# A change to a kernel

A Trainium2 kernel in raw Bass. Each change is traced through the code before it is run; then its result is given, and at the end why.

## The inputs

From the reference program:

~~~python
kernel_name = 'mk_gnn_ffn_d2_gnn_r16_41ebc5'
~~~

The reference program's inputs, by name, type and shape:

~~~text
x: float32 [6250, 256]
src: int32 [100000]
dst: int32 [100000]
edge_weight: float32 [100000]
L0_gnn_weight_l: float32 [256, 256]
L0_gnn_bias_l: float32 [256]
L0_gnn_weight_r: float32 [256, 256]
L0_gnn_bias_r: float32 [256]
L0_ffn_Wr: float32 [256, 8]
L0_ffn_br: float32 [8]
L0_ffn_W1: float32 [8, 256, 256]
L0_ffn_b1: float32 [8, 256]
L0_ffn_g1: float32 [8, 256]
L0_ffn_be1: float32 [8, 256]
L0_ffn_m1: float32 [8, 256]
L0_ffn_v1: float32 [8, 256]
L0_ffn_W2: float32 [8, 256, 256]
L0_ffn_b2: float32 [8, 256]
L0_ffn_g2: float32 [8, 256]
L0_ffn_be2: float32 [8, 256]
L0_ffn_m2: float32 [8, 256]
L0_ffn_v2: float32 [8, 256]
L0_ffn_Wo: float32 [8, 256, 256]
L0_ffn_bo: float32 [8, 256]
L1_gnn_weight: float32 [256, 256]
L1_gnn_bias: float32 [256]
L1_ffn_router_w: float32 [32, 256]
L1_ffn_router_b: float32 [32]
L1_ffn_W1: float32 [32, 256, 64]
L1_ffn_b1: float32 [32, 64]
L1_ffn_W2: float32 [32, 64, 256]
L1_ffn_b2: float32 [32, 256]
~~~

## The kernel

This version passes the check below. Parts that the changes do not touch are left out, as marked.

~~~python
import itertools
import math
from contextlib import ExitStack
import numpy as np
import concourse.bass as bass
from concourse import mybir
F32 = mybir.dt.float32
F32R = mybir.dt.float32r
BF16 = mybir.dt.bfloat16
I32 = mybir.dt.int32
U32 = mybir.dt.uint32
ALU = mybir.AluOpType
ACT = mybir.ActivationFunctionType
AX = mybir.AxisListType
P = 128
N_NODES = 6250
D = 256
F = D // P
E_EDGES = 100000
EXPERTS0 = 8
EXPERTS1 = 32
HID1 = 64
PAIRS = EXPERTS1 * HID1 // P
# ... lines 24 to 26 left out
W4 = 4 * P
U = 4
# ... lines 29 to 32 left out
TR = EDGE_TILES // GT
REACH = U
GS = 4
# ... lines 36 to 38 left out
HI_ROW, LO_ROW = 32, 64
TABLE_ROWS = ROWS + P
NTILES = ROWS // P
NG = -(-NTILES // GS)
WIDTHS = (1,) + (GS,) * (NG - 1)
FIRST_TILE = tuple(itertools.accumulate(WIDTHS, initial=0))
# ... lines 45 to 61 left out
def build(nc, x, src, dst, wgt, wl, wr, bl, br, gw, gbr, w1, b1, g1, be1, m1, v1,
          w2, b2, g2, be2, m2, v2, wo, bo, lw, lb, rw, rb, mw1, mb1r, mw2, mb2, out):
    ctx = ExitStack()
    with ctx:
# ... lines 66 to 68 left out
        def sem(name):
            taken.append(nc.alloc_semaphore(name))
            return taken[-1]
# ... lines 72 to 81 left out
        ident = sb("ident", [P, P])
# ... lines 83 to 91 left out
        bank = [ctx.enter_context(nc.psum_tensor(f"bank{i}", [P, 512], F32)) for i in range(8)]
# ... lines 93 to 140 left out
        def ln_normalise(s, acc, xn, tiles):
            for k in tiles:
# ... lines 143 to 153 left out
        def ln_transpose(pe, g, s, xn=xn):
            for k in range(GT):
                pe.wait_ge(s.xn, g * GT + k + 1)
                pe.wait_ge(s.xt, g * GT + (k - 1 if k >= 2 else 0))
                for f in range(F):
                    last = nc.tensor.transpose(bank[k % 2][:, f * P:(f + 1) * P],
                                               xn[:, k, f * P:(f + 1) * P], ident[:, :])
# ... lines 161 to 163 left out
        with ExitStack() as c1:
# ... lines 165 to 206 left out
            with ExitStack() as cc, nc.Block() as block:
# ... lines 208 to 225 left out
                lag, same = w0_f, rel_f
# ... lines 227 to 250 left out
                def edge_rows(buf, i):
                    flat = buf[0:TR, :, :].rearrange("r a b -> r (a b)")
                    return flat[:, i * GT * P:(i + 1) * GT * P].rearrange("r (j p) -> r j p", j=GT)
# ... lines 254 to 257 left out
                def _(pool):
                    nc.gpsimd.memset(zeros, 0.0).then_inc(s_zero, 1)
                    nc.gpsimd.memset(ident[:, :], 0.0).then_inc(s_idx, 1)
# ... lines 261 to 264 left out
                    nc.gpsimd.affine_select(out=ident[:, :], in_=ident[:, :], compare_op=ALU.not_equal,
# ... lines 266 to 284 left out
                    first = node_i[:, :].rearrange("p (t j) -> p t j", t=NTILES)
                    nc.gpsimd.iota(first[:, :, 0:REACH], pattern=[[P, NTILES], [0, REACH]], base=-P,
                                   channel_multiplier=0).then_inc(s_const, 1)
                    nc.gpsimd.iota(first[:, :, REACH:], pattern=[[P, NTILES], [0, EDGE_TILES // NTILES - REACH]],
# ... lines 289 to 406 left out
                def _(pe):
                    def turn(i, rows):
                        if i >= 2:
                            pe.wait_ge(s_ecol, i - 1)
                        nc.tensor.transpose(bank[i % 2][:, 0:TR], rows, ident[0:TR, 0:TR]).then_inc(s_etr, 1)
# ... lines 412 to 487 left out
                def _(dve):
# ... lines 489 to 497 left out
                    nc.vector.memset(lag[:, :], 0.0)
# ... lines 499 to 533 left out
                    for j in range(1, CB):
# ... lines 535 to 537 left out
                        nc.vector.tensor_tensor(by_block(lag)[:, :, j:], by_block(lag)[:, :, j:],
# ... lines 539 to 607 left out
                    def ranks(b):
# ... lines 609 to 620 left out
                        nc.vector.tensor_tensor(rank[:, cols], rank[:, cols], lag[:, cols], ALU.add).then_inc(s_rank, 1)
# ... lines 622 to 665 left out
        def edge_block(layer, gather_f, scatter_f, scatter_rows):
# ... lines 667 to 677 left out
            with ExitStack() as c2, nc.Block() as block:
# ... lines 679 to 681 left out
                row = [sb2(f"row{b}", [P, U * P], I32) for b in range(2)]
# ... lines 683 to 699 left out
                def _(sp):
                    with sp.If(sp.value_load(apart[:, :], min_val=0, max_val=1) == 1):
                        sp.wait_ge(s_zero, 1)
                        sp.dma_start(tabs[0][ROWS:TABLE_ROWS, :], zeros[:, 0:D]).then_inc(s_clear, 16)
                        for u in range(1, U):
                            flat = tabs[u].rearrange("(p r) d -> p (r d)", p=P)
                            for c in range(5):
                                sp.dma_start(flat[:, c * 2560:(c + 1) * 2560], zeros[:, :]).then_inc(s_clear, 16)
                        def body(i):
                            for b in range(2):
                                if later(i):
                                    wait_apart(sp, s_count, i * (2 * U) + (b - 1) * U)
                                sp.dma_start(row[b][:, :], scatter_rows[bass.ds((i * 2 + b) * (U * P), U * P)]
# ... lines 713 to 715 left out
                def _(dve):
                    with dve.If(dve.value_load(apart[:, :], min_val=0, max_val=1) == 1):
                        def body(i):
                            for b in range(2):
# ... lines 720 to 723 left out
                                for u in range(U):
                                    col = g * U + u
                                    nc.vector.tensor_scalar(wmat[:, b, u, :], row[b][:, u * P:(u + 1) * P],
# ... lines 727 to 729 left out
                                for u in range(U):
                                    col = g * U + u
                                    nc.vector.scalar_tensor_tensor(
                                        junk[:, u, :], row[b][:, u * P:(u + 1) * P], scatter_f[:, bass.ds(col, 1)],
# ... lines 734 to 751 left out
                def _(pool):
                    with pool.If(pool.value_load(apart[:, :], min_val=0, max_val=1) == 1):
# ... lines 754 to 762 left out
                        def scatter(g, b, u, first=False):
                            pool.wait_ge(s_copy, g * U + u + 1)
                            if not first:
# ... lines 766 to 774 left out
                        for u in range(U):
                            gather(0, 1, u)
                            scatter(0, 0, u, first=True)
# ... lines 778 to 835 left out
        def sum_tables(layer):
            tb = Tables(f"t{layer}")
            s_back = sem(f"t{layer}_back")
            with nc.Block() as block:
                @block.sync
                def _(sp):
                    with sp.If(sp.value_load(apart[:, :], min_val=0, max_val=1) == 1):
                        with sp.Fori(0, GROUPS) as g:
                            def acc_free():
                                wait_apart(sp, s_back, g * 16)
                            tables_load(sp, g, tb, layer, acc_free)
                            wait_apart(sp, tb.used, g * (U - 1) + U - 1)
                            sp.dma_start(node_rows(acc_tab[layer][0], g), acc[:, :, :]).then_inc(s_back, 16)
                        sp.wait_ge(s_back, 16 * GROUPS)
# ... lines 850 to 858 left out
        with ExitStack() as c3, nc.Block() as block:
# ... lines 860 to 918 left out
            stats = sb3("stats", [P, GS, 6])
            stats4 = sb3("stats4", [P, GS, 6])
# ... lines 921 to 924 left out
            xraw, rl = (edge_cols[:, b * F * W4:(b + 1) * F * W4].rearrange("p (f n) -> p f n", f=F) for b in range(2))
            iota_i = xraw[:, 0, 0:2 * P].bitcast(I32)
            xhi = sb3("xhi", [P, F, W4], F32R)
            xlo = sb3("xlo", [P, F, W4], F32R)
            x4 = sb3("x4", [P, F, 2 * P])
            glog = sb3("glog", [P, GS, EXPERTS0])
            gate = sb3("gate", [P, 2, GS, EXPERTS0])
            gm = sb3("gm", [P, GS])
            gateT = sb3("gateT", [EXPERTS0, W4])
            hhi = [sb3(f"hhi{l}", [P, F, W4], F32R) for l in range(2)]
            hlo = [sb3(f"hlo{l}", [P, F, W4], F32R) for l in range(2)]
# ... lines 936 to 943 left out
            def width(g):
                return WIDTHS[g]
            def tile(g, k):
                return FIRST_TILE[g] + k
            READY = [edges_end(tile(g, width(g) - 1)) for g in range(NG)]
            FFN = []
            for g in range(NG):
                FFN.append(max(READY[g] + 5, FFN[-1] + 2 * EXPERTS0 if g else 0))
            STEPS = NG * EXPERTS0
# ... lines 953 to 955 left out
            DONE = [FFN[g] + 2 * EXPERTS0 + 2 for g in range(NG)]
            SLOTS = DONE[-1] + 6
            OUTS = [sum(width(m // EXPERTS0) for m in range(n)) for n in range(STEPS + 1)]
            USES = []
            for g in range(NG):
                pairs = range((width(g) + 1) // 2)
                last = g == NG - 1
# ... lines 963 to 973 left out
            SLOTS = max(SLOTS, USES[-1][0] + 2)
            def pair_width(g, j):
                return min(2, width(g) - 2 * j)
            def node_tiles(s):
                t, r = divmod(s, U)
                pairs = ((t - 1, 0), (t, P)) if r == 0 else ((t, 0), (t + 1, P)) if r == U - 1 else ((t, 0),)
                return [(q, at) for q, at in pairs if 0 <= q < NTILES]
            def tile_bank(t):
                return bank[6 + t % 2][:, 0:D]
            def out_tile(k):
                return bank[4 + k // 2][:, (k % 2) * D:(k % 2) * D + D]
            store = (acc, part, xn)
            def row(g, k):
                return store[g % 3][:, k, :]
            def group_rows(g, a=0, b=None):
                return store[g % 3][:, a:width(g) if b is None else b, :]
# ... lines 990 to 993 left out
            def tile_rows(table, g, a=0, b=None):
                b = width(g) if b is None else b
# ... lines 996 to 1000 left out
            def three(outp, hi_l, lo_l, hi_r, lo_r, first, last):
                nc.tensor.matmul(outp, hi_l, hi_r, start=first, stop=False)
                nc.tensor.matmul(outp, hi_l, lo_r, start=False, stop=False)
                return nc.tensor.matmul(outp, lo_l, hi_r, start=False, stop=last)
# ... lines 1005 to 1016 left out
            def _(sp):
# ... lines 1018 to 1041 left out
                for g in range(NG):
                    wait_apart(sp, s_base, g + 1)
                    sp.dma_start(tile_rows(acc_tab[1][0], g), group_rows(g)).then_inc(s_bst, 16)
                    for j in range((width(g) + 1) // 2):
# ... lines 1046 to 1048 left out
                    if g + 3 < NG:
                        load(g + 3)
                sp.wait_ge(s_bst, 16 * NG)
                sp.wait_ge(s_hst, 16 * HSTORES[NG])
            @block.scalar
            def _(act):
# ... lines 1055 to 1065 left out
                def relus(l, n):
                    g, e = divmod(n, EXPERTS0)
                    w = width(g) * P
# ... lines 1069 to 1076 left out
                    for m in range(F):
                        act.wait_ge(s_mm[l], 2 * n + m + 1)
                        nc.scalar.activation(rl[:, m, 0:w], bank[(i + m) % 3][:, 0:w], ACT.Relu,
# ... lines 1080 to 1084 left out
                def read_bank(i):
# ... lines 1086 to 1092 left out
                    elif what == "gateT":
                        act.wait_ge(s_made, i + 1)
                        n = width(g) * P
# ... lines 1096 to 1106 left out
                for s in range(SLOTS):
# ... lines 1108 to 1113 left out
                    if s + 1 in FFN:
                        g = FFN.index(s + 1)
                        w = width(g) * P
                        act.wait_ge(s_free, USE_NO["turn", g, (width(g) - 1) // 2] + 1)
# ... lines 1118 to 1120 left out
                    if s - 1 in READY:
                        g = READY.index(s - 1)
                        t, w = tile(g, 0), width(g)
                        act.wait_ge(s_var, t + w)
                        nc.scalar.activation(scale[:, t:t + w], var[:, t:t + w], ACT.Sqrt).then_inc(s_sd, 1)
                    if s - 6 in READY:
                        g = READY.index(s - 6)
                        act.wait_ge(s_gate, 5 * g + 2)
                        nc.scalar.activation(gate[:, g % 2, 0:width(g), :], glog[:, 0:width(g), :], ACT.Exp).then_inc(s_gexp, 1)
                    if s - 1 in DONE:
                        g = DONE.index(s - 1)
                        t, w = tile(g, 0), width(g)
# ... lines 1133 to 1144 left out
            def _(pe):
                def edges(s):
                    for t, at in node_tiles(s):
# ... lines 1148 to 1151 left out
                    for u in range(U):
                        for t, at in node_tiles(s):
                            begins = u == 0 and s == max(t * U - 1, 0)
                            ends = u == U - 1 and s + 1 == edges_end(t)
                            lhs = hot[:, s % 2, u, at:at + P]
# ... lines 1157 to 1159 left out
                def layer(l, n):
                    g, e = divmod(n, EXPERTS0)
                    w = width(g) * P
# ... lines 1163 to 1179 left out
                def outputs(n):
# ... lines 1181 to 1186 left out
                    for k in range(width(g)):
                        for f in range(F):
                            last = three(out_tile(k), hhi[1][:, f, k * P:(k + 1) * P], hlo[1][:, f, k * P:(k + 1) * P],
                                         whi[2][:, e, f, :], wlo[2][:, e, f, :], f == 0, f == F - 1)
                    last.then_inc(s_mm[2], 1)
                def make_bank(i):
# ... lines 1193 to 1196 left out
                    if what == "turn":
                        pe.wait_ge(s_xn, tile(g, 2 * j + w))
                        for k in range(w):
                            for f in range(F):
                                last = nc.tensor.transpose(bank[3][:, k * D + f * P:k * D + (f + 1) * P],
                                                           before(2 * j + k)[:, f * P:(f + 1) * P], ident[:, :])
                    elif what == "logit":
                        if g == 0:
                            pe.wait_ge(s_small, 240)
                        for k in range(width(g)):
# ... lines 1207 to 1210 left out
                    elif what == "gateT":
                        pe.wait_ge(s_gate, 5 * g + 5)
                        for k in range(width(g)):
                            last = nc.tensor.transpose(bank[3][0:EXPERTS0, k * P:(k + 1) * P], gate[:, g % 2, k, :],
                                                       ident[:, :])
# ... lines 1216 to 1220 left out
                    elif what == "turn4":
                        pe.wait_ge(s_xn4, tile(g, 2 * j + w))
                        for k in range(w):
                            for f in range(F):
                                last = nc.tensor.transpose(bank[3][:, k * D + f * P:k * D + (f + 1) * P],
                                                           behind(j)[:, k, f * P:(f + 1) * P], ident[:, :])
# ... lines 1227 to 1232 left out
                for s in range(SLOTS):
# ... lines 1234 to 1244 left out
            def _(dve):
# ... lines 1246 to 1259 left out
                def lower_half(l, n):
                    w = width(n // EXPERTS0) * P
# ... lines 1262 to 1264 left out
                def bias_done(g, s):
                    done = [USE_NO["bias", g, j] + 1 for j in range((width(g) + 1) // 2) if READY[g] + 9 + j < s]
                    return max(done, default=0)
                def add_out(n, s):
# ... lines 1269 to 1275 left out
                    for k in range(width(g)):
                        nc.vector.scalar_tensor_tensor(row(g, k), out_tile(k), gate[:, g % 2, k, e:e + 1], row(g, k),
# ... lines 1278 to 1290 left out
                def logits(i):
                    _, _, g, _ = USES[i]
                    w = width(g)
# ... lines 1294 to 1304 left out
                def gates(g):
                    w = width(g)
# ... lines 1307 to 1326 left out
                for s in range(SLOTS):
# ... lines 1328 to 1337 left out
                    if s + 1 in FFN:
                        g = FFN.index(s + 1)
                        w = width(g) * P
# ... lines 1341 to 1343 left out
                    for g in range(NG):
                        for k in range(width(g)):
                            t = tile(g, k)
                            if edges_end(t) == s:
                                dve.wait_ge(s_prod, s)
                                dve.wait_ge(s_accin, g * 16 + 16)
                                nc.vector.tensor_tensor(row(g, k), tile_bank(t), row(g, k), ALU.add).then_inc(s_sum, 1)
                                dve.wait_ge(s_sum, t + 1)
                                nc.vector.bn_stats(stats[:, k, :], row(g, k)).then_inc(s_stats, 1)
# ... lines 1353 to 1356 left out
                    if s - 1 in READY:
                        g = READY.index(s - 1)
                        t, w = tile(g, 0), width(g)
                        dve.wait_ge(s_sd, g + 1)
                        newton(t, w, s_newton, 5 * g)
                        if g:
                            dve.wait_ge(s_made, USE_NO["turn", g - 1, (width(g - 1) - 1) // 2] + 1)
                        for k in range(w):
                            nc.vector.tensor_scalar(before(k), row(g, k), mean[:, t + k, 0:1], scale[:, t + k:t + k + 1],
# ... lines 1366 to 1374 left out
                    if s in DONE:
                        g = DONE.index(s)
                        t, w = tile(g, 0), width(g)
                        dve.wait_ge(s_out, OUTS[(g + 1) * EXPERTS0])
                        for k in range(w):
                            last = nc.vector.bn_stats(stats4[:, k, :], row(g, k))
# ... lines 1381 to 1387 left out
                    if s - 1 in DONE:
                        g = DONE.index(s - 1)
                        t, w = tile(g, 0), width(g)
# ... lines 1391 to 1394 left out
                        for k in range(w):
                            nc.vector.tensor_scalar(behind(k // 2)[:, k % 2, :], row(g, k), mean[:, t + k, 0:1],
# ... lines 1397 to 1437 left out
        with ExitStack() as c4, nc.Block() as block:
# ... lines 1439 to 1443 left out
            s_msg = sem("n1_msg")
            s_hi = sem("n1_hi")
            s_lo = sem("n1_lo")
            s_hot = sem("n1_hot")
            s_prod = sem("n1_prod")
            s_accin = sem("n1_accin")
            s_sum = sem("n1_sum")
            s_stats = sem("n1_stats")
            s_aggr = sem("n1_aggr")
            s_var = sem("n1_var")
            s_sd = sem("n1_sd")
            s_newton = sem("n1_newton")
            s_xn = sem("n1_xn")
            s_tr = sem("n1_tr")
            s_xt = sem("n1_xt")
            s_xsplit = sem("n1_xsplit")
            s_log = sem("n1_log")
            s_pick = sem("n1_pick")
            s_oh = sem("n1_oh")
            s_ohtr = sem("n1_ohtr")
            s_oht = sem("n1_oht")
            s_wt = sem("n1_wt")
            s_wt2 = sem("n1_wt2")
            s_wt3 = sem("n1_wt3")
            s_wup = sem("n1_wup")
            s_wsplit = sem("n1_wsplit")
            s_sel = sem("n1_sel")
            s_selc = sem("n1_selc")
            s_h = sem("n1_h")
            s_r = sem("n1_r")
            s_used = sem("n1_used")
            s_y = sem("n1_y")
            s_st = sem("n1_st")
            lent_to = [0]
            def lent(shape):
                n = math.prod(shape)
                flat = list_cols[:, lent_to[0]:lent_to[0] + n]
                lent_to[0] += n
                return flat if len(shape) == 1 else flat.rearrange("p (a b) -> p a b", b=shape[1])
            w1h = sb4("n1_w1h", [P, F, EXPERTS1 * HID1], F32R)
            w1l = sb4("n1_w1l", [P, F, EXPERTS1 * HID1], F32R)
            w2h = sb4("n1_w2h", [P, PAIRS, D], F32R)
            w2l = sb4("n1_w2l", [P, PAIRS, D], F32R)
            b2h = sb4("n1_b2h", [EXPERTS1, D], F32R)
            b2l = sb4("n1_b2l", [EXPERTS1, D], F32R)
            rws = lent([F, EXPERTS1])
            rbs = lent([EXPERTS1])
            io_i = sb4("n1_io_i", [P, EXPERTS1], I32)
            io_f = sb4("n1_io_f", [P, EXPERTS1])
            stage = sb4("n1_stage", [P, PAIRS * P])
            sel_f = stage[0:LO_ROW + 1, :]
            sel = sb4("n1_sel", [LO_ROW + 1, PAIRS * P], F32R)
            s_b1 = sem("n1_b1")
            s_fill = sem("n1_fill")
            rows = sb4("n1_rows", [P, 3 * GS, D])
            stats = sb4("n1_stats", [P, 2, 6])
            mean = lent([NTILES, 2])
            var = lent([NTILES])
            scale = lent([NTILES])
            nwt = lent([NTILES])
            xnr = lent([D])
            xnt = lent([F, P])
            xnh = sb4("n1_xnh", [P, 2, F, W4], F32R)
            xnl = sb4("n1_xnl", [P, 2, F, W4], F32R)
            ohT = sb4("n1_ohT", [LO_ROW + 1, 2, W4], F32R)
            lg = sb4("n1_lg", [P, EXPERTS1])
            mx = sb4("n1_mx", [P, 8])
            mi = sb4("n1_mi", [P, 8], U32)
            mf = sb4("n1_mf", [P, 1])
            oh = sb4("n1_oh", [P, 2, EXPERTS1])
# ... lines 1514 to 1519 stand in the diff
            iota_f = lent([2 * P])
            rel_n = rel_f
            s_node = sem("n1_node")
            got = sb4("n1_got", [P, RING, U, D])
            mhi = sb4("n1_mhi", [P, 3, U, D], F32R)
            mlo = sb4("n1_mlo", [P, 2, U, D], F32R)
            hot = sb4("n1_hot", [P, 2, U, 2 * P], F32R)
            CUT = GT * D
            flat = [a[:, :, :].rearrange("p k d -> p (k d)") for a in (acc, part, xn)]
            w1_at = (0, CUT // F, 2 * CUT // F, EXPERTS1 * HID1)
            PIECES = [(w1h[:, :, w1_at[i]:w1_at[i + 1]], w1l[:, :, w1_at[i]:w1_at[i + 1]],
                       flat[i][:, 0:F * (w1_at[i + 1] - w1_at[i])].rearrange("p (f n) -> p f n", f=F),
                       mw1.rearrange("(f p) n -> p f n", p=P)[:, :, w1_at[i]:w1_at[i + 1]]) for i in range(3)]
            w2_rows = ((0, GT), (GT, 2 * GT), (2 * GT, PAIRS))
            for i, (a, b) in enumerate(w2_rows):
                at = W4 if i == 2 else 0
                PIECES.append((w2h[:, a:b, :], w2l[:, a:b, :],
                               flat[i][:, at:at + (b - a) * D].rearrange("p (q d) -> p q d", d=D),
# ... lines 1538 to 1549 stand in the diff
                t, r = divmod(s - lag - U, U)
                return t if r == 0 and 0 <= t < NTILES else None
            def step_at(s):
                return s - FIRST if 0 <= s - FIRST < NG * PAIRS else None
            def width(g):
                return WIDTHS[g]
            def node_tiles(s):
                t, r = divmod(s, U)
                pairs = ((t - 1, 0), (t, P)) if r == 0 else ((t, 0), (t + 1, P)) if r == U - 1 else ((t, 0),)
# ... lines 1559 to 1566 stand in the diff
                g = group_of(t)
                return rows[:, g % 3 * GS + t - FIRST_TILE[g], :]
            def group_slot(t):
                g = group_of(t)
                return g % 2, (t - FIRST_TILE[g]) * P
            @block.gpsimd
            def _(pool):
                nc.gpsimd.iota(iota_i[:, :], pattern=[[1, 2 * P]], base=0, channel_multiplier=0).then_inc(s_node, 1)
                first = node_i[:, :].rearrange("p (t j) -> p t j", t=NTILES)
                nc.gpsimd.iota(first[:, :, 0:REACH], pattern=[[P, NTILES], [0, REACH]], base=-P,
                               channel_multiplier=0).then_inc(s_node, 1)
                nc.gpsimd.iota(first[:, :, REACH:], pattern=[[P, NTILES], [0, EDGE_TILES // NTILES - REACH]],
                               base=0, channel_multiplier=0).then_inc(s_node, 1)
                pool.wait_ge(s_gidx, 1)
                for s in range(EGROUPS):
                    if s == RING:
                        nc.gpsimd.iota(io_i[:, :], pattern=[[1, EXPERTS1]], base=0, channel_multiplier=0).then_inc(s_sel, 1)
                        v = sel_f[0:EXPERTS1, :].rearrange("e (x h) -> e x h", h=HID1)
                        pool.wait_ge(s_fill, 1)
                        nc.gpsimd.affine_select(out=v, in_=v, compare_op=ALU.not_equal, fill=0.0, base=0,
                                                pattern=[[-1, EXPERTS1], [0, HID1]], channel_multiplier=1).then_inc(s_sel, 1)
                    if s >= RING:
                        wait_apart(pool, s_lo, s - RING + 1)
                    for u in range(U):
                        nc.gpsimd.indirect_dma_start(
                            got[:, s % RING, u, :], None, h_tab[1],
                            bass.IndirectOffsetOnAxis(gidx[:, s * U + u:s * U + u + 1], 0),
                            bounds_check=ROWS - 1, oob_is_err=True).then_inc(s_got[s % RING], 16)
            @block.sync
            def _(sp):
                def tile_rows(table, g):
                    return table[FIRST_TILE[g] * P:FIRST_TILE[g + 1] * P, :].rearrange("(k p) d -> p k d", p=P)
                def group_rows(g):
                    return rows[:, g % 3 * GS:g % 3 * GS + width(g), :]
                for g in range(NG + 2):
                    if g < NG:
                        if g:
                            wait_apart(sp, s_accin, g * 16)
                        if g >= 3:
                            wait_apart(sp, s_st, (g - 2) * 16)
                        sp.dma_start(group_rows(g), tile_rows(acc_tab[1][0], g)).then_inc(s_accin, 16)
                    if g == 0:
                        for i in LOAD_ORDER[:4]:
                            sp.dma_start(PIECES[i][2], PIECES[i][3]).then_inc(s_wt, 16)
                        sp.dma_start(b2s[:, :], mb2).then_inc(s_wt, 16)
                        sp.dma_start(rws[:, :, :], rw.rearrange("(f p) e -> p f e", p=P)).then_inc(s_wt, 16)
                        sp.dma_start(rbs[:, :], rb.partition_broadcast(P)).then_inc(s_wt, 16)
                        wait_apart(sp, s_fill, 1)
                        for at in (HI_ROW, LO_ROW):
                            sp.dma_start(sel_f[at:at + 1, :], mb1r).then_inc(s_b1, 16)
                        for i, landed in zip(LOAD_ORDER[4:], (s_wt2, s_wt3)):
                            wait_apart(sp, s_wsplit, LOADED_BEHIND[i])
                            sp.dma_start(PIECES[i][2], PIECES[i][3]).then_inc(landed, 16)
                    if g >= 2:
                        wait_apart(sp, s_y, FIRST_TILE[g - 1])
                        sp.dma_start(tile_rows(out, g - 2), group_rows(g - 2)).then_inc(s_st, 16)
                sp.wait_ge(s_st, 16 * NG)
            @block.scalar
            def _(act):
                def messages(s):
                    act.wait_ge(s_got[s % RING], (s // RING + 1) * (16 * U))
                    for u in range(U):
                        c = s * U + u
                        last = nc.scalar.activation(got[:, s % RING, u, :], got[:, s % RING, u, :], ACT.Copy,
                                                    scale=wgt_f[:, c:c + 1])
                    last.then_inc(s_msg, 1)
                    act.wait_ge(s_msg, s + 1)
                    if s >= 3:
                        act.wait_ge(s_prod, s - 2)
                    nc.scalar.activation(mhi[:, s % 3, :, :], got[:, s % RING, :, :], ACT.Copy).then_inc(s_hi, 1)
                act.wait_ge(s_keep, 1)
# ... lines 1638 to 1643 stand in the diff
                        w = width(g) * P
                        act.wait_ge(s_h, n + 1)
                        if n >= 2:
                            act.wait_ge(s_used, n - 1)
                        nc.scalar.activation(hrh[:, n % 2, 0:w], bank[n % 2][:, 0:w], ACT.Relu).then_inc(s_r, 1)
                    t = tile_at(s, AT_NORM)
                    if t is not None:
                        act.wait_ge(s_var, t + 1)
                        nc.scalar.activation(scale[:, t:t + 1], var[:, t:t + 1], ACT.Sqrt).then_inc(s_sd, 1)
                    t = tile_at(s, AT_TURN + 1)
                    if t is not None:
                        b, at = group_slot(t)
                        act.wait_ge(s_tr, t + 1)
                        act.wait_ge(s_log, t)
                        act.wait_ge(s_xsplit, t)
                        turned = bank[2][:, 0:D].rearrange("p (f n) -> p f n", f=F)
                        nc.scalar.activation(xnt[:, :, :], turned, ACT.Copy).then_inc(s_xt, 1)
                        if group_of(t) >= 2:
                            act.wait_ge(s_h, (group_of(t) - 1) * PAIRS)
                        nc.scalar.activation(xnh[:, b, :, at:at + P], turned, ACT.Copy).then_inc(s_xt, 1)
                    t = tile_at(s, AT_MASK + 1)
                    if t is not None:
                        b, at = group_slot(t)
                        act.wait_ge(s_ohtr, t + 1)
                        if group_of(t) >= 2:
                            act.wait_ge(s_h, (group_of(t) - 1) * PAIRS)
                        nc.scalar.activation(ohT[0:EXPERTS1, b, at:at + P], bank[3][0:EXPERTS1, P:2 * P],
                                             ACT.Copy).then_inc(s_oht, 1)
                    if s + AHEAD < EGROUPS:
                        messages(s + AHEAD)
                    if s in WEIGHT_SLOTS:
                        i = WEIGHT_SLOTS.index(s)
                        if i < 4:
                            act.wait_ge(s_wt, 112)
                        else:
                            act.wait_ge((s_wt2, s_wt3)[i - 4], 16)
                        upper, _, raw, _ = PIECES[LOAD_ORDER[i]]
                        nc.scalar.activation(upper, raw, ACT.Copy).then_inc(s_wup, 1)
            @block.tensor
            def _(pe):
                def edges(s):
                    for t, at in node_tiles(s):
                        if t >= 2 and s == t * U - 1:
                            pe.wait_ge(s_sum, t - 1)
                    pe.wait_ge(s_hot, s + 1)
                    pe.wait_ge(s_lo, s + 1)
                    for u in range(U):
                        for t, at in node_tiles(s):
                            begins = u == 0 and s == max(t * U - 1, 0)
                            ends = u == U - 1 and s + 1 == edges_end(t)
                            lhs = hot[:, s % 2, u, at:at + P]
                            nc.tensor.matmul(tile_bank(t), lhs, mhi[:, s % 3, u, :], start=begins, stop=False)
                            last = nc.tensor.matmul(tile_bank(t), lhs, mlo[:, s % 2, u, :], start=False, stop=ends)
                    last.then_inc(s_prod, 1)
                def hidden(n):
                    g, q = divmod(n, PAIRS)
                    w = width(g) * P
                    if q == 0:
                        pe.wait_ge(s_oht, FIRST_TILE[g + 1])
                        pe.wait_ge(s_xsplit, FIRST_TILE[g + 1])
                    if n >= 2:
                        pe.wait_ge(s_rl, n - 1)
                    to = bank[n % 2][:, 0:w]
                    for f in range(F):
                        hi_w, lo_w = w1h[:, f, q * P:(q + 1) * P], w1l[:, f, q * P:(q + 1) * P]
                        hi_x, lo_x = xnh[:, g % 2, f, 0:w], xnl[:, g % 2, f, 0:w]
                        nc.tensor.matmul(to, hi_w, hi_x, start=(f == 0), stop=False)
                        nc.tensor.matmul(to, hi_w, lo_x, start=False, stop=False)
                        nc.tensor.matmul(to, lo_w, hi_x, start=False, stop=False)
                    nc.tensor.matmul(to, sel[:, q * P:(q + 1) * P], ohT[:, g % 2, 0:w],
# ... lines 1714 to 1737 stand in the diff
                        edges(s)
                    n = step_at(s - OUTPUT)
                    if n is not None:
                        outputs(n)
                    n = step_at(s)
                    if n is not None:
                        if n == 0:
                            pe.wait_ge(s_selc, 7)
                            pe.wait_ge(s_wsplit, 6)
                        hidden(n)
                    t = tile_at(s, AT_TURN)
                    if t is not None:
                        pe.wait_ge(s_xn, t + 1)
                        pe.wait_ge(s_xt, 2 * t)
                        for f in range(F):
                            last = nc.tensor.transpose(bank[2][:, f * P:(f + 1) * P],
                                                       xnr[:, f * P:(f + 1) * P], ident[:, :])
                        last.then_inc(s_tr, 1)
                    t = tile_at(s, AT_LOG)
                    if t is not None:
                        pe.wait_ge(s_wt, 112)
                        pe.wait_ge(s_xt, 2 * t + 1)
                        pe.wait_ge(s_oht, t)
                        for f in range(F):
                            last = nc.tensor.matmul(bank[3][:, 0:EXPERTS1], xnt[:, f, :], rws[:, f, :],
                                                    start=(f == 0), stop=(f == F - 1))
                        last.then_inc(s_log, 1)
                    t = tile_at(s, AT_MASK)
# ... lines 1766 to 1771 stand in the diff
                nc.vector.tensor_scalar(wgt_f[:, :], wgt_f[:, :], keep[:, 0:1], None, ALU.mult).then_inc(s_keep, 1)
                dve.wait_ge(s_node, 3)
                nc.vector.tensor_copy(iota_f[:, :], iota_i[:, :]).then_inc(s_node, 1)
                nc.vector.tensor_tensor(rel_n[:, :], dst_f[:, :], node_i[:, :], ALU.subtract).then_inc(s_node, 1)
                dve.wait_ge(s_node, 5)
                def messages(s):
                    n = 2 * P if s % U in (0, U - 1) else P
                    if s >= 2:
                        dve.wait_ge(s_prod, s - 1)
                    nc.vector.tensor_tensor(hot[:, s % 2, :, 0:n], iota_f[:, 0:n].unsqueeze(1).broadcast_to([P, U, n]),
                                            rel_n[:, s * U:s * U + U].unsqueeze(2).broadcast_to([P, U, n]),
                                            ALU.is_equal).then_inc(s_hot, 1)
                    dve.wait_ge(s_hi, s + 1)
                    nc.vector.tensor_tensor(mlo[:, s % 2, :, :], got[:, s % RING, :, :],
                                            mhi[:, s % 3, :, :].bitcast(F32), ALU.subtract).then_inc(s_lo, 1)
                nc.vector.memset(sel_f[:, :], 0.0).then_inc(s_selc, 1)
                nc.vector.memset(fill[:, :], 0.0).then_inc(s_selc, 1)
                dve.wait_ge(s_selc, 2)
                nc.vector.memset(sel_f[0:EXPERTS1, :], FAR_BELOW).then_inc(s_fill, 1)
                for at in (HI_ROW, LO_ROW):
# ... lines 1792 to 1804 stand in the diff
                    if n is not None:
                        w = width(n // PAIRS) * P
                        dve.wait_ge(s_r, n + 1)
                        if n >= 2:
                            dve.wait_ge(s_used, n - 1)
                        nc.vector.scalar_tensor_tensor(hrl[:, n % 2, 0:w], bank[n % 2][:, 0:w], 0.0,
                                                       hrh[:, n % 2, 0:w].bitcast(F32),
                                                       ALU.max, ALU.subtract).then_inc(s_rl, 1)
                    t = tile_at(s, AT_SUM)
                    if t is not None:
                        dve.wait_ge(s_prod, edges_end(t))
                        dve.wait_ge(s_accin, group_of(t) * 16 + 16)
                        nc.vector.tensor_tensor(row(t), tile_bank(t), row(t), ALU.add).then_inc(s_sum, 1)
                        dve.wait_ge(s_sum, t + 1)
                        nc.vector.bn_stats(stats[:, t % 2, :], row(t)).then_inc(s_stats, 1)
                        dve.wait_ge(s_stats, t + 1)
                        nc.vector.bn_aggr(mean[:, t, :], stats[:, t % 2, :]).then_inc(s_aggr, 1)
                        dve.wait_ge(s_aggr, t + 1)
                        nc.vector.tensor_scalar(var[:, t:t + 1], mean[:, t, 1:2], LN_EPS, None, ALU.add).then_inc(s_var, 1)
                    t = tile_at(s, AT_NORM)
                    if t is not None:
                        r, v, x = scale[:, t:t + 1], var[:, t:t + 1], nwt[:, t:t + 1]
                        dve.wait_ge(s_sd, t + 1)
                        nc.vector.reciprocal(r, r).then_inc(s_newton, 1)
                        dve.wait_ge(s_newton, t * 5 + 1)
                        nc.vector.tensor_tensor(x, r, r, ALU.mult).then_inc(s_newton, 1)
                        dve.wait_ge(s_newton, t * 5 + 2)
                        nc.vector.tensor_tensor(x, x, v, ALU.mult).then_inc(s_newton, 1)
                        dve.wait_ge(s_newton, t * 5 + 3)
                        nc.vector.tensor_scalar(x, x, -0.5, 1.5, ALU.mult, ALU.add).then_inc(s_newton, 1)
                        dve.wait_ge(s_newton, t * 5 + 4)
                        nc.vector.tensor_tensor(r, r, x, ALU.mult).then_inc(s_newton, 1)
                        dve.wait_ge(s_newton, t * 5 + 5)
                        dve.wait_ge(s_tr, t)
                        nc.vector.tensor_scalar(xnr[:, :], row(t), mean[:, t, 0:1], r,
                                                ALU.subtract, ALU.mult).then_inc(s_xn, 1)
                    t = tile_at(s, AT_LOG)
                    if t is not None:
                        b, at = group_slot(t)
                        dve.wait_ge(s_xt, 2 * t + 2)
                        if group_of(t) >= 2:
                            dve.wait_ge(s_h, (group_of(t) - 1) * PAIRS)
                        nc.vector.tensor_tensor(xnl[:, b, :, at:at + P], xnt[:, :, :],
                                                xnh[:, b, :, at:at + P].bitcast(F32), ALU.subtract).then_inc(s_xsplit, 1)
                    t = tile_at(s, AT_PICK)
                    if t is not None:
                        dve.wait_ge(s_wt, 112)
                        dve.wait_ge(s_log, t + 1)
                        nc.vector.tensor_tensor(lg[:, :], bank[3][:, 0:EXPERTS1], rbs[:, :], ALU.add).then_inc(s_pick, 1)
                        wait_apart(dve, s_pick, t * 4 + 1)
                        nc.vector.max(mx[:, :], lg[:, :]).then_inc(s_pick, 1)
                        wait_apart(dve, s_pick, t * 4 + 2)
                        nc.vector.max_index(mi[:, :], mx[:, :], lg[:, :]).then_inc(s_pick, 1)
                        dve.wait_ge(s_pick, t * 4 + 3)
                        nc.vector.tensor_copy(mf[:, :], mi[:, 0:1]).then_inc(s_pick, 1)
                        dve.wait_ge(s_pick, t * 4 + 4)
                        if t >= 2:
                            dve.wait_ge(s_ohtr, t - 1)
                        nc.vector.tensor_scalar(oh[:, t % 2, :], io_f[:, :], mf[:, 0:1], None,
                                                ALU.is_equal).then_inc(s_oh, 1)
                    if s == CONST_SLOT:
                        dve.wait_ge(s_wt, 112)
                        dve.wait_ge(s_b1, 32)
                        dve.wait_ge(s_sel, 2)
                        dve.wait_ge(s_selc, 4)
                        nc.vector.tensor_copy(sel[:, :], sel_f[:, :]).then_inc(s_selc, 1)
                        nc.vector.tensor_copy(io_f[:, :], io_i[:, :])
                        for b in range(2):
                            nc.vector.tensor_copy(ohT[:, b, :], fill[:, :])
                        nc.vector.tensor_copy(b2h[:, :], b2s[:, :]).then_inc(s_selc, 1)
# ... lines 1875 to 1877 left out
                        nc.vector.tensor_tensor(b2l[:, :], b2s[:, :], b2h[:, :].bitcast(F32),
# ... lines 1879 to 1888 left out
def kernel(x, src, dst, edge_weight, L0_gnn_weight_l, L0_gnn_bias_l, L0_gnn_weight_r, L0_gnn_bias_r,
# ... lines 1890 to 1907 left out
    arrays = [
# ... lines 1909 to 1914 left out
        np.asarray(L1_ffn_W1).transpose(1, 0, 2).reshape(D, EXPERTS1 * HID1),
        np.asarray(L1_ffn_b1).reshape(1, EXPERTS1 * HID1),
        np.asarray(L1_ffn_W2).reshape(EXPERTS1 * HID1, D), L1_ffn_b2,
# ... lines 1918 to 1928 left out
~~~

## The check

Each version is built for the chip and then run in the instruction-level simulator with its race detector on. The run must end, and the outputs must be finite and agree with the reference within bounds. A version can fail by a data race, a semaphore race, a deadlock, NaN or inf, wrong values, a read of memory that it has not written, or a refusal by the build. The simulator fills memory that was never written with NaN and refuses most reads of bytes that still belong to an earlier tile. The race detector takes semaphore waits and drains, with what follows from them, as order. Queue order serves between TensorE's matmuls and transposes, except in the row-tile case below; on another engine it does not order a compute instruction's write after an earlier compute instruction's read, whatever the distance. It also counts as data races, when nothing orders them, two engines on one PSUM bank and 32-partition quadrant, reads included; two matmuls from different row tiles of one tiling mode into one bank and quadrant; and two Pool instructions in which different Q7 cores both read or both write the same 16 partitions, the cores being counted from each operand's start partition. A wait on an engine's compute instruction covers its earlier compute instructions. Most reads of SBUF or PSUM bytes last written under another tensor's name are refused, padding included.

## Change 1, to the kernel above

~~~diff
--- before.py
+++ after.py
@@ -1514,6 +1514,8 @@
             hrh = sb4("n1_hrh", [P, 2, W4], F32R)
             hrl = sb4("n1_hrl", [P, 2, W4], F32R)
             s_rl = sem("n1_rl")
+            s_yt = sem("n1_yt")
+            s_back = sem("n1_back")
             gidx = src_f[:, :].bitcast(I32)
             node_i = stage[:, 0:EDGE_TILES].bitcast(I32)
             iota_i = stage[:, EDGE_TILES:EDGE_TILES + 2 * P].bitcast(I32)
@@ -1538,12 +1540,13 @@
                                mw2.rearrange("(q p) d -> p q d", p=P)[:, a:b, :]))
             LOADED_BEHIND = (0, 0, 0, 1, 2, 0)
             LOAD_ORDER = (0, 1, 2, 5, 3, 4)
+            yt = flat[0][:, 0:F * W4].rearrange("p (f n) -> p f n", f=F)
             fill = flat[2][0:LO_ROW + 1, 2 * W4:3 * W4]
             b2s = flat[2][0:EXPERTS1, 3 * W4:3 * W4 + D]
             AT_SUM, AT_NORM, AT_TURN, AT_LOG, AT_PICK, AT_MASK, AT_FFN = 1, 2, 3, 4, 5, 6, 7
             RELU, OUTPUT, AHEAD = 1, 2, 2
             FIRST = WIDTHS[0] * U + AT_FFN
-            SLOTS = FIRST + NG * PAIRS + OUTPUT + 1
+            SLOTS = FIRST + NG * PAIRS + OUTPUT + 3
             def edges_end(t):
                 return min(t * U + U + 1, EGROUPS)
             def tile_at(s, lag):
@@ -1559,8 +1562,20 @@
                 return [(q, at) for q, at in pairs if 0 <= q < NTILES]
             def tile_bank(t):
                 return bank[6 + t % 2][:, 0:D]
-            def out_tile(k):
-                return bank[4 + k // 2][:, (k % 2) * D:(k % 2) * D + D]
+            def out_half(f, w):
+                return bank[4 + f][:, 0:w]
+            def back(t):
+                return bank[2 + t % 2][:, D:2 * D]
+            def done_at(s, lag):
+                n = s - FIRST - OUTPUT - lag
+                return n // PAIRS if 0 <= n < NG * PAIRS and n % PAIRS == PAIRS - 1 else None
+            def back_at(s, lag):
+                tiles = []
+                for pair in range(GS // 2):
+                    g = done_at(s, lag + pair + 1)
+                    if g is not None:
+                        tiles += range(FIRST_TILE[g] + 2 * pair, FIRST_TILE[g] + min(2 * pair + 2, width(g)))
+                return tiles
             def group_of(t):
                 return (t + GS - WIDTHS[0]) // GS
             def row(t):
@@ -1638,6 +1653,14 @@
                 for s in range(AHEAD):
                     messages(s)
                 for s in range(SLOTS):
+                    g = done_at(s, 1)
+                    if g is not None:
+                        w = width(g) * P
+                        act.wait_ge(s_used, (g + 1) * PAIRS)
+                        if g:
+                            act.wait_ge(s_back, FIRST_TILE[g])
+                        for f in range(F):
+                            nc.scalar.activation(yt[:, f, 0:w], out_half(f, w), ACT.Relu).then_inc(s_yt, 1)
                     n = step_at(s - RELU)
                     if n is not None:
                         g, q = divmod(n, PAIRS)
@@ -1714,24 +1737,23 @@
                                      start=False, stop=True).then_inc(s_h, 1)
                 def outputs(n):
                     g, q = divmod(n, PAIRS)
+                    w = width(g) * P
                     if q == 0:
                         if g:
-                            pe.wait_ge(s_y, FIRST_TILE[g])
-                        for k in range(width(g)):
-                            experts = ohT[0:EXPERTS1, g % 2, k * P:(k + 1) * P]
-                            nc.tensor.matmul(out_tile(k), experts, b2h[:, :],
-                                             start=(k % 2 == 0), stop=False, skip_group_check=True)
-                            nc.tensor.matmul(out_tile(k), experts, b2l[:, :],
-                                             start=False, stop=False, skip_group_check=True)
+                            pe.wait_ge(s_yt, F * g)
+                        for f in range(F):
+                            experts = ohT[0:EXPERTS1, g % 2, 0:w]
+                            nc.tensor.matmul(out_half(f, w), b2h[:, f * P:(f + 1) * P], experts,
+                                             start=True, stop=False)
+                            nc.tensor.matmul(out_half(f, w), b2l[:, f * P:(f + 1) * P], experts,
+                                             start=False, stop=False)
                     pe.wait_ge(s_rl, n + 1)
-                    for k in range(width(g)):
-                        hi_r, lo_r = hrh[:, n % 2, k * P:(k + 1) * P], hrl[:, n % 2, k * P:(k + 1) * P]
-                        nc.tensor.matmul(out_tile(k), hi_r, w2h[:, q, :], start=False, stop=False,
-                                         skip_group_check=True)
-                        nc.tensor.matmul(out_tile(k), hi_r, w2l[:, q, :], start=False, stop=False,
-                                         skip_group_check=True)
-                        last = nc.tensor.matmul(out_tile(k), lo_r, w2h[:, q, :], start=False,
-                                                stop=(q == PAIRS - 1), skip_group_check=True)
+                    hi_r, lo_r = hrh[:, n % 2, 0:w], hrl[:, n % 2, 0:w]
+                    for f in range(F):
+                        hi_w, lo_w = w2h[:, q, f * P:(f + 1) * P], w2l[:, q, f * P:(f + 1) * P]
+                        nc.tensor.matmul(out_half(f, w), hi_w, hi_r, start=False, stop=False)
+                        nc.tensor.matmul(out_half(f, w), lo_w, hi_r, start=False, stop=False)
+                        last = nc.tensor.matmul(out_half(f, w), hi_w, lo_r, start=False, stop=(q == PAIRS - 1))
                     last.then_inc(s_used, 1)
                 for s in range(SLOTS):
                     if s < EGROUPS:
@@ -1766,6 +1788,16 @@
                     if t is not None:
                         pe.wait_ge(s_oh, t + 1)
                         nc.tensor.transpose(bank[3][0:EXPERTS1, P:2 * P], oh[:, t % 2, :], ident[:, :]).then_inc(s_ohtr, 1)
+                    for t in back_at(s, 0):
+                        g = group_of(t)
+                        k = t - FIRST_TILE[g]
+                        pe.wait_ge(s_yt, F * g + F)
+                        if t >= 2:
+                            pe.wait_ge(s_y, t - 1)
+                        for f in range(F):
+                            last = nc.tensor.transpose(back(t)[:, f * P:(f + 1) * P], yt[:, f, k * P:(k + 1) * P],
+                                                       ident[:, :])
+                        last.then_inc(s_back, 1)
             @block.vector
             def _(dve):
                 nc.vector.tensor_copy(gidx, src_f[:, :]).then_inc(s_gidx, 1)
@@ -1792,13 +1824,9 @@
                     nc.vector.memset(fill[at:at + 1, :], 1.0).then_inc(s_selc, 1)
                 messages(0)
                 for s in range(SLOTS):
-                    n = step_at(s - OUTPUT - 1)
-                    if n is not None and n % PAIRS == PAIRS - 1:
-                        g = n // PAIRS
-                        dve.wait_ge(s_used, n + 1)
-                        for k in range(width(g)):
-                            at = row(FIRST_TILE[g] + k)
-                            nc.vector.scalar_tensor_tensor(at, out_tile(k), 0.0, at, ALU.max, ALU.add).then_inc(s_y, 1)
+                    for t in back_at(s, 1):
+                        dve.wait_ge(s_back, t + 1)
+                        nc.vector.tensor_tensor(row(t), back(t), row(t), ALU.add).then_inc(s_y, 1)
                     if s + 1 < EGROUPS:
                         messages(s + 1)
                     n = step_at(s - RELU)
~~~

### Trace

1. The hunks in order.
 - Semaphores `s_yt` and `s_back` are added.
 - `yt` becomes a view of `flat[0]` (`acc`), columns 0:1024. `SLOTS` grows by 2.
 - `out_tile` gives way to `out_half(f, w)` in banks 4 and 5, and to `back(t)` in `bank[2 + t % 2][:, D:2 * D]`. `done_at` and `back_at` are added.
 - ACT: a Relu from banks 4/5 into `yt`, waiting on `s_used` and `s_back`, incrementing `s_yt`.
 - PE `outputs`: operands swapped, so features lie on partitions and nodes on columns. The wait on `s_y` becomes one on `s_yt`.
 - PE: a new block of transposes from `yt` into `back(t)`, incrementing `s_back`.
 - DVE: the add into `row(t)` now reads `back(t)`. Its wait is on `s_back`.

2. Constants. 6250 nodes give NTILES = 49 and NG = 13, with WIDTHS = 1, then twelve 4s. PAIRS = 16. FIRST = 4 + 7 = 11. `FIRST_TILE[g]` = 4g - 3 for g >= 1. The views fill = 1024:1536 and b2s = 1536:1792 in `flat[2]` need 1792 columns, so GT = 7. `yt` takes 1024 of `flat[0]`'s 1792 columns, and fits.

3. Does `yt` overwrite weight pieces still being split? Pieces 0 and 3 pass through `flat[0]`. The first `yt` write is at `done_at(s, 1)` for g = 0: s - 14 = 15, so s = 29, behind `act.wait_ge(s_used, 16)`. PE reaches those outputs only after `pe.wait_ge(s_wsplit, 6)`, and a matmul's completion carries that. The bytes are free, and are written before PE reads them under the same tensor, because PE waits `s_yt` at F * g + F.

4. Are the new matmuls legal and right? `out_half` is [128, w], lhsT `b2h[:, f*P:(f+1)*P]` is [32, 128], and rhs `ohT[0:32, ., 0:w]` is [32, w], with w at most 512, one bank. Each f has its own bank, so `start=True` in bank 4 clears no bits of bank 5. Then hi*hi, lo*hi and hi*lo accumulate, as before. Relu before transposition gives the same values. The F32 transposes use `ident`, on partitions 0..127. Operands and arithmetic hold.

5. Can it hang? Group g's last output is at PE slot 28 + 16g. ACT takes `yt` at slot 29 + 16g. PE's `outputs` with q = 0 for g + 1 at slot 29 + 16g waits `s_yt` 2(g+1), which needs only the `s_used` from slot 28. PE transposes back at 29 + 16g (pair 0) and 30 + 16g (pair 1). DVE adds at 30 + 16g and 31 + 16g. The last is 31 + 192 = 223, and SLOTS = 11 + 208 + 2 + 3 = 224, so slots 0..223 include it. PE's `s_y >= t - 1` for pair 1 needs DVE's pair 0, in slot 30, which waits only on earlier PE work. For g = 1 ACT needs `s_back` 1, from slot 29. No cycle.

6. Is `yt` free for group g? ACT waits `s_back >= FIRST_TILE[g]`, hence every transpose of earlier groups. Banks 4/5: the next group waits `s_yt >= F * g`, after both Relu reads. Both close.

7. Banks 2 and 3 now have two uses. Bank 2 columns 0:256 hold the turn: PE writes at s = 7 + 4t, ACT reads twice at s = 8 + 4t. Bank 3 holds logits (PE at 8 + 4t, DVE reads at 9 + 4t) and the mask (PE at 10 + 4t, ACT at 11 + 4t). The Trainium skill's PSUM page says two different engines on one bank and 32-partition quadrant collide even at disjoint columns, so the halves need order.

8. Group 0: back(0) is bank 2, written by PE at slot 29. ACT's second read of the turn for tile 5 is in its slot 28, ahead of the `yt` Relus, and PE's wait on `s_yt` 2 covers it. DVE reads back(0) at the top of slot 30. PE's turn of tile 6 in slot 31 waits `s_xn` 7, incremented later in DVE slot 30. Ordered.

9. Group 1, pair 0, slot 45. `back_at(45, 0)`: `done_at(45, 1)` has n = 31, so g = 1, tiles 1 and 2. back(1) is bank 3, columns 256:512. DVE in slot 45 has AT_PICK tile (45 - 9)/4 = 9 and runs `tensor_tensor(lg, bank[3][:, 0:EXPERTS1], rbs, ALU.add)`, after `s_log` 10 from PE slot 44. Does anything put PE's transpose after this read?
 - For t = 1: `s_yt` >= 4, and no `s_y` wait since t < 2.
 - ACT gave `s_yt` 4 at the start of its slot 45, having waited `s_used` 32 and `s_back` 1. Neither reaches DVE slot 45.
 - `edges(45)` needs `s_hot` and `s_lo` 46, made by `messages(45)` in DVE slot 44.
 - `outputs(32)` needs `s_rl` 33, made at DVE slot 44. `hidden(34)` needs `s_rl` 33 too, and its q = 2 adds no other wait.
 The mask transpose waits `s_oh`, but comes in slot 46, for tile 9. No wait on `s_pick` exists on PE. In the other direction, DVE waits only `s_log` 10, which predates back(1). PE's write and DVE's read of bank 3, all quadrants, are unordered.

10. Group 1, pair 1: PE writes back(4), bank 2, in slot 46, and DVE reads it in slot 47 after `s_back` 5. PE in slot 47 turns tile (47 - 7)/4 = 10 into bank 2. Its waits are `s_xn` 11 (DVE slot 46) and `s_xt` 20. `edges(47)` needs `messages(47)` from DVE slot 46, and `outputs(34)` needs `s_rl` 35, slot 46. DVE's read at the top of slot 47 is behind none of these. A second unordered pair, repeated for later groups.

11. Weighing. Values, space, legality and progress hold. The bank 3 pair in slot 45 is met first, and the bank 2 pair in slot 47 follows. Both are missing orders in the semaphore graph rather than timing accidents, so a race detector working from waits should report a PSUM bank conflict between PE and DVE.

Verdict before the run: it fails with a data race (chance of passing: 4 in 100).

### Result

The version failed with a data race.

~~~text
PsumBankConflict: PSUM bank conflict (core 0): DVE READ(bank3) and the earlier PE WRITE(bank3) both use PSUM bank 3, partitions 0-31, and nothing orders them: the earlier instruction is PE instruction #11019 and engine DVE is only synchronized with PE instructions through #10992.
Prior Instruction I-34062 :  PE Matmult out=[dt.float32@bank3_set+384:[[512, 128], [1, 128]]] in=[dt.float32@ident_set:[[128, 128], [1, 128]], dt.float32@acc_set+512:[[1792, 128], [1, 128]]] start_tensor_calc=True stop_tensor_calc=True is_transpose=True tile_size=(128, 128) tile_position=(0, 0)  update:S[n1_back]++1
Current Instruction I-40197 : DVE TensorTensor wait:S[n1_log]>=10 out=[dt.float32@n1_lg_set:[[32, 128], [1, 32]]] in=[dt.float32@bank3_set:[[512, 128], [1, 32]], dt.float32@list_cols_set+64:[[1568, 128], [1, 32]]] op=AluOpType.add  update:S[n1_pick]++1
~~~

## Trying a fix

Step 9 found this: the prior PE Matmult into bank3+384 is the f = 1 transpose of back(1), and the current DVE TensorTensor waiting on n1_log >= 10 is its tile 9 logit add. #11019 lies past #10992, the last PE instruction DVE is synchronized with.

~~~diff
--- before.py
+++ after.py
@@ -1768,4 +1768,7 @@
                             pe.wait_ge(s_wsplit, 6)
                         hidden(n)
+                    added = back_at(s, 1)
+                    if added:
+                        pe.wait_ge(s_y, added[-1] + 1)
                     t = tile_at(s, AT_TURN)
                     if t is not None:
@@ -1793,4 +1796,6 @@
                         k = t - FIRST_TILE[g]
                         pe.wait_ge(s_yt, F * g + F)
+                        pe.wait_ge(s_oh, min((s - AT_PICK) // U, NTILES))
+                        pe.wait_ge(s_oht, min((s - AT_MASK) // U, NTILES))
                         if t >= 2:
                             pe.wait_ge(s_y, t - 1)
~~~

In slot 45 `s_oh` 10 orders back(1) after the logit read. In slot 46 `s_oht` 10 orders back(3) after ACT's mask read. The `s_y` waits put the mask, turn and logits behind the adds. PE slot 46 now needs ACT slot 47, which needs only earlier PE work, so no cycle appears. Both counts stop at 49. A left-out dependency is the remaining risk, and a small one. Chance of passing: 86 in 100.

The patched version passed the check.

The pass confirms that the added waits leave no race or deadlock the check sees. They cure the fault; no hunk was tested alone, and nothing was run on a chip. The forecast's ACT slot 47 "needs only earlier PE work" is false: ACT's earlier slots also wait on DVE through `s_var` and on gathers through `s_got`. Those waits lead to no later PE work, so no cycle follows. Given up is some overlap: PE slot 46 waits for ACT's slot 47 mask read. Group 0, which uses bank 2 alone, did not need the `s_oh` wait.

## Why change 1 failed

The rule is by bank and 32-partition quadrant, different columns included. It comes from the stated check and the Trainium skill's PSUM page. Before the change bank 3 held only logits and mask, and `s_log`, `s_oh`, `s_ohtr` and `s_oht` ordered those accesses; the tile outputs had banks 4 and 5 to themselves. A chip can be harmed: the same page reports PSUM_COLLISION and wrong data when a TensorE write overlaps a VectorE read there. Whether the two overlap in time here was not run.

The trace in hindsight. The verdict was right, and steps 9 and 10 decide it. Three side statements are false. Step 5 says that the wait on `s_yt` 2(g+1) "needs only the `s_used` from slot 28": for g >= 1 ACT also waits `s_back` at `FIRST_TILE[g]`, and the `s_used` comes from slot 28 + 16g. Step 5 also says "DVE's pair 0, in slot 30": group 0 has width 1 and no pair 1, and the first such case, group 1, has its pair 0 added in DVE slot 46. Step 9 says "DVE waits only `s_log` 10": the code also has `dve.wait_ge(s_wt, 112)`, and the slot's earlier waits reach `s_prod` 45 and `s_used` 32, all PE slot 44 work or older. The trace also leaves out further bank 3 pairs at group 1. Among them are PE's mask transpose in slot 46 against DVE's read of back(1), back(3) in slot 46 against ACT's mask read in slot 47, and that ACT read against DVE's reads of back(1) and back(3), since two reads by different engines count as well. Neither these nor step 10's pair was reported by a run; the patched version orders them through `s_y` and `s_oht`.

To carry over. When a new PSUM result is placed in unused columns of a bank already in use, list every write and read, new and old, of that bank in the same 32-partition quadrants. For each pair on different engines, find the waits that put one before the other, since disjoint columns give no protection.
